# A change to a kernel

A Trainium2 kernel in Tile for eight cores. Each change is traced through the code before it is run; then its result is given, and at the end why.

## The inputs

From the reference program:

~~~python
kernel_name = 'mk_early_fusion_d1_tok_img256_r4_e97e09'
~~~

The reference program's inputs, by name, type and shape, before any split over the cores:

~~~text
x: bfloat16 [32, 1, 224, 224]
txt: bfloat16 [32, 32, 64]
L0_tok_W: bfloat16 [64, 64]
L0_tok_b: bfloat16 [64]
L0_attn_Wq: bfloat16 [64, 64]
L0_attn_bq: bfloat16 [64]
L0_attn_Wk: bfloat16 [64, 64]
L0_attn_bk: bfloat16 [64]
L0_attn_Wv: bfloat16 [64, 64]
L0_attn_bv: bfloat16 [64]
L0_ffn_router_w1: bfloat16 [64, 32]
L0_ffn_router_b1: bfloat16 [32]
L0_ffn_router_w2: bfloat16 [32, 6]
L0_ffn_router_b2: bfloat16 [6]
L0_ffn_expert_w1: bfloat16 [6, 64, 64]
L0_ffn_expert_b1: bfloat16 [6, 64]
L0_ffn_expert_w2: bfloat16 [6, 64, 64]
L0_ffn_expert_b2: bfloat16 [6, 64]
L0_ffn_expert_w3: bfloat16 [6, 64, 64]
L0_ffn_expert_b3: bfloat16 [6, 64]
~~~

## The kernel

This version passes the check below.

~~~python
import numpy as np
import ml_dtypes
from concourse import bass, mybir
from concourse.libnrt import PhysicalAddress, get_dma_mask_from_physical, logical_to_physical_core_id
F32 = mybir.dt.float32
BF = mybir.dt.bfloat16
ACTF = mybir.ActivationFunctionType
ALU = mybir.AluOpType
AX = mybir.AxisListType
I32 = mybir.dt.int32
ENG = mybir.EngineType
D = 64
NT = 7
TP = 117
TOK = NT * TP
TW = 832
NP = 480
EPS = 1e-5
BLK = ((0, 4), (4, 7))
N_RANKS = 8
T_A = (50.0 / 64.0) ** 8
T_C = (20.0 / 8.0) ** 2
def input_shard_spec():
    ax = ("core_a", "core_b", "hbm")
    return {"x": (ax, None, None, None), "txt": (ax, None, None)}
def _consts():
    eye = np.eye(128, dtype=np.float32)
    c = np.zeros((128, 256), np.float32)
    c[:64, 0:64] = c[:64, 64:128] = np.eye(64) - 1.0 / 64
    c[:64, 128:192] = c[:64, 192:256] = np.eye(64)
    one = np.zeros((128, 2), np.float32)
    one[:64, 0] = one[64:, 1] = 1.0 / 64
    tie = np.zeros((128, 12), np.float32)
    tie[96, :] = np.tile((5 - np.arange(6)) * 2e-6, 2)
    return np.concatenate([eye, c, one, tie, np.ones((128, 128))], axis=1).astype(ml_dtypes.bfloat16)
def _spread():
    m = np.zeros((128, 2, 3, 2, 64), np.float32)
    for h in range(2):
        for e in range(6):
            m[64 * h + e, h, e // 2, e % 2, :] = 1.0
    return m.reshape(128, 768).astype(ml_dtypes.bfloat16)
def _peers(arm):
    rank = arm.logical % N_RANKS
    base = arm.logical - rank
    phys = [logical_to_physical_core_id(base + r, arm.node_id_4) for r in range(N_RANKS)]
    dst = PhysicalAddress.from_phys(phys[0], node_id=arm.node_id_4)
    masks = [get_dma_mask_from_physical(p, phys[0]) for p in phys]
    return rank, dst, masks
def kernel(tc, ins, outs):
    nc = tc.nc
    out = outs[0]
    names = {k.replace("L0_", ""): v for k, v in ins.items()}
    act = nc.scalar.activation
    dve = nc.vector
    mm = nc.tensor.matmul
    with (
        tc.sbuf_pool(name="wts", bufs=1) as wp,
        tc.sbuf_pool(name="data", bufs=1) as dp,
        tc.sbuf_pool(name="small", bufs=2) as sp,
        tc.psum_pool(name="pss", bufs=2) as pss,
        tc.psum_pool(name="pso", bufs=1) as pso,
        tc.psum_pool(name="psb", bufs=2) as psb,
        tc.psum_pool(name="psa", bufs=1) as psa,
    ):
        turn = [0]
        def gps(name, tag="b"):
            if tag == "any":
                tag = "abbc"[turn[0] % 4]
                turn[0] += 1
            pool = pss if tag == "s" else psb if tag == "b" else psa
            return pool.tile([128, 512], F32, name=name, tag=tag)
        nc.scalar.preload_act_table_set("natural_log_exp_and_others")
        x_sb = dp.tile([112, 8 * 224], BF, name="x_sb")
        nc.sync.dma_start(
            out=x_sb[:],
            in_=names["x"][:, :, :, :].rearrange("b c (h p) w -> (b c h) (p w)", p=8),
        )
        cst = wp.tile([128, 526], BF, name="cst")
        ctab = nc.inline_tensor(_consts(), name="ctab")
        nc.scalar.dma_start(out=cst[:], in_=ctab[:, :])
        ident = cst[:, 0:128]
        Cm = cst[0:64, 128:192]
        CmD = cst[0:64, 128:256]
        I64 = cst[0:64, 0:64]
        I64D = cst[0:64, 256:384]
        mean1 = cst[:, 384:386]
        w_qkv = wp.tile([64, 5, 64], BF, name="w_qkv")
        for j in (3, 4):
            nc.scalar.dma_start(out=w_qkv[:, j, :], in_=names["tok_W"][:, :])
        WD = w_qkv[:, 3:5, :].rearrange("d a k -> d (a k)")
        txt_sb = dp.tile([128, 64], BF, name="txt_sb")
        nc.sync.dma_start(out=txt_sb[:], in_=names["txt"][:, :, :].rearrange("b n d -> (b n) d"))
        bcol = wp.tile([64, 3], BF, name="bcol")
        for j, n in enumerate(("tok_b", "attn_bv", "attn_bq")):
            nc.gpsimd.dma_start(out=bcol[:, j : j + 1], in_=names[n][:].unsqueeze(1))
        for j, n in enumerate(("attn_Wq", "attn_Wk", "attn_Wv")):
            nc.sync.dma_start(out=w_qkv[:, j, :], in_=names[n][:, :])
        Wq, Wk, Wv = (w_qkv[:, j, :] for j in range(3))
        bds = wp.tile([128, 5, 128], BF, name="bds")
        dve.memset(bds[:], 0.0)
        wcbd, wbd, cbd, abd, wr1 = (bds[:, j, :] for j in range(5))
        xpT = dp.tile([128, 2, TW], BF, name="xpT")
        dve.memset(xpT[:], 0.0)
        epst = wp.tile([128, 1], F32, name="epst")
        dve.memset(epst[:], EPS)
        xh = [dp.tile([128, TW], BF, name=f"xh{q}") for q in range(2)]
        sqs = [dp.tile([128, TW], BF, name=f"sq{q}") for q in range(2)]
        xc = [dp.tile([128, TW], BF, name=f"xc{q}") for q in range(2)]
        V = [dp.tile([128, NT, 2, 65], BF, name=f"V{q}") for q in range(2)]
        G = [dp.tile([128, 2, TOK], BF, name=f"G{q}") for q in range(2)]
        adj = dp.tile([128, TOK], BF, name="adj")
        nc.gpsimd.memset(adj[:], 0.0)
        xadd = dp.tile([128, 1], F32, name="xadd")
        nc.gpsimd.memset(xadd[:], 0.0)
        xk1 = dp.tile([128, TW], BF, name="xk1")
        wv2 = wp.tile([128, 128], BF, name="wv2")
        nc.gpsimd.memset(wv2[:], 0.0)
        for q in range(2):
            nc.gpsimd.memset(xh[q][:, TOK:TW], 0.0)
            nc.gpsimd.memset(xc[q][:, TOK:TW], 0.0)
            nc.gpsimd.memset(sqs[q][:, TOK:TW], 0.0)
            nc.gpsimd.memset(V[q][:, :, :, 64:65], 1.0)
            nc.gpsimd.memset(G[q][:], 0.0)
            if q == 0:
                w1raw = wp.tile([64, 416], BF, name="w1raw")
                nc.gpsimd.dma_start(
                    out=w1raw[:, 0:384].rearrange("d (e h) -> d e h", e=6),
                    in_=names["ffn_expert_w1"][:, :, :].rearrange("e d h -> d e h"),
                )
                nc.gpsimd.dma_start(out=w1raw[:, 384:416], in_=names["ffn_router_w1"][:, :])
        w1p = wp.tile([128, 2, 384], BF, name="w1p")
        nc.gpsimd.memset(w1p[:], 0.0)
        w2bd = wp.tile([128, 3, 128], BF, name="w2bd")
        nc.gpsimd.memset(w2bd[:], 0.0)
        wr2 = wp.tile([128, 12], BF, name="wr2")
        nc.gpsimd.memset(wr2[:], 0.0)
        b3bd = wp.tile([128, 2, 2, 64], BF, name="b3bd")
        nc.gpsimd.memset(b3bd[:], 0.0)
        b3r = wp.tile([128, 64], BF, name="b3r")
        nc.gpsimd.memset(b3r[:], 0.0)
        b2bd = wp.tile([128, 3, 130], BF, name="b2bd")
        nc.gpsimd.memset(b2bd[:], 0.0)
        w2v = names["ffn_expert_w2"][:, :, :].rearrange("(k s) h f -> s h k f", s=2)
        for s in range(2):
            nc.sync.dma_start(out=w2bd[64 * s : 64 * s + 64, :, 64 * s : 64 * s + 64], in_=w2v[s])
        w3 = wp.tile([128, 3, 64], BF, name="w3")
        nc.sync.dma_start(
            out=w3[:], in_=names["ffn_expert_w3"][:, :, :].rearrange("(k s) f o -> (s f) k o", s=2)
        )
        b12 = wp.tile([128, 6], BF, name="b12")
        for j, n in enumerate(("ffn_expert_b1", "ffn_expert_b2")):
            nc.gpsimd.dma_start(
                out=b12[:, 3 * j : 3 * j + 3],
                in_=names[n][:, :].rearrange("(k s) h -> (s h) k", s=2),
            )
        br1 = wp.tile([64, 1], BF, name="br1")
        for s in range(2):
            nc.sync.dma_start(out=wr2[32 * s : 32 * s + 32, 6 * s : 6 * s + 6], in_=names["ffn_router_w2"][:, :])
            nc.gpsimd.dma_start(out=br1[32 * s : 32 * s + 32, :], in_=names["ffn_router_b1"][:].unsqueeze(1))
            nc.sync.dma_start(out=b3r[64 * s : 64 * s + 6, :], in_=names["ffn_expert_b3"][:, :])
            nc.sync.dma_start(out=wr2[64:65, 6 * s : 6 * s + 6], in_=names["ffn_router_b2"][:].unsqueeze(0))
        nc.sync.dma_start(out=wr2[96:97, :], in_=ctab[96:97, 386:398])
        def per_block(shape, name, n=4):
            return [dp.tile(shape, BF, name=f"{name}{j}") for j in range(n)]
        P = per_block([128, NT, 2, NP], "P", 2)
        h2T = per_block([128, NP], "h2T")
        sq2 = per_block([128, NP], "sq2")
        xh2 = per_block([128, NP], "xh2")
        rh = per_block([128, NP], "rh")
        wT = per_block([128, NP], "wT")
        wt = per_block([128, 4, 2, 64], "wt")
        wbc = per_block([128, 2, 3, NP], "wbc", 2)
        h1 = per_block([128, 2, 3, NP], "h1")
        h2w = per_block([128, 2, 3, NP], "h2w")
        for j in range(4):
            lo, hi = BLK[j % 2]
            n = (hi - lo) * TP
            if j < 2:
                nc.gpsimd.memset(P[j][:, :, :, n : n + 12], 0.0)
            for t in (h2T, sq2, wT):
                nc.gpsimd.memset(t[j][:, n : n + 12], 0.0)
            nc.gpsimd.memset(h2w[j][:, :, :, n : n + 12], 0.0)
            nc.gpsimd.memset(rh[j][0:64, n : n + 12], 0.0)
            nc.gpsimd.memset(rh[j][64:97, :], 1.0)
            nc.gpsimd.memset(wt[j][:], 0.0)
        spread = wp.tile([128, 2, 3, 128], BF, name="spread")
        stab = nc.inline_tensor(_spread(), name="stab")
        nc.sync.dma_start(out=spread[:].rearrange("p h k c -> p (h k c)"), in_=stab[:, :])
        h2r = {g: dp.tile([128, 2, 3, NP], BF, name=f"h2r{g}") for g in (2, 3)}
        mine, every = [], []
        for q in range(2):
            for j, (lo, hi) in enumerate(BLK):
                mine.append(dp.tile([128, 2, (hi - lo) * 64], BF, name=f"mine{q}{j}"))
                every.append(dp.tile([128, N_RANKS, 2 * (hi - lo) * 64], BF, name=f"every{q}{j}"))
                nc.gpsimd.memset(mine[-1][96:128], 0.0)
        ps = gps("ps_w", "any")
        mm(ps[:, 0:64], lhsT=WD, rhs=Cm, start=True, stop=True)
        mm(ps[:, 64:128], lhsT=WD, rhs=I64, start=True, stop=True)
        mm(ps[:, 128:192], lhsT=CmD, rhs=I64, start=True, stop=True)
        for s in range(2):
            r = slice(64 * s, 64 * s + 64)
            dve.tensor_copy(out=bds[r, 0:3, r], in_=ps[r, 0:192].rearrange("p (a b) -> p a b", a=3))
        ps = gps("ps_b", "any")
        mm(ps[:, 0:1], lhsT=CmD, rhs=bcol[:, 0:1], start=True, stop=True)
        mm(ps[:, 1:2], lhsT=I64D, rhs=bcol[:, 0:1], start=True, stop=True)
        mm(ps[:, 2:3], lhsT=I64D, rhs=bcol[:, 0:1], start=True, stop=False)
        mm(ps[:, 2:3], lhsT=I64D, rhs=bcol[:, 1:2], start=False, stop=True)
        bias = wp.tile([128, 4], F32, name="bias")
        dve.tensor_copy(out=bias[:, 0:3], in_=ps[:, 0:3])
        def attn_weights():
            ps = gps("ps_a1", "s")
            mm(ps[0:64, 0:64], lhsT=Wq, rhs=I64, start=True, stop=True)
            mm(ps[0:64, 64:128], lhsT=Wk, rhs=Cm, start=True, stop=True)
            mm(ps[0:64, 128:192], lhsT=Wv, rhs=I64, start=True, stop=True)
            qkT = wp.tile([64, 3, 2, 64], BF, name="qkT")
            dve.tensor_copy(
                out=qkT[:],
                in_=ps[0:64, 0:192].rearrange("p (a b) -> p a b", a=3).unsqueeze(2).to_broadcast([64, 3, 2, 64]),
            )
            qD, kD, vD = (qkT[:, a].rearrange("p a b -> p (a b)") for a in range(3))
            ps = gps("ps_a2", "s")
            mm(ps[:, 0:64], lhsT=qD, rhs=qkT[:, 1, 0, :], start=True, stop=True)
            mm(ps[:, 64:65], lhsT=kD, rhs=bcol[:, 2:3], start=True, stop=True)
            mm(ps[:, 128:192], lhsT=vD, rhs=I64, start=True, stop=True)
            dve.tensor_scalar(bias[:, 3:4], ps[:, 64:65], 0.125, None, op0=ALU.mult)
            for s in range(2):
                r = slice(64 * s, 64 * s + 64)
                dve.tensor_scalar(abd[r, r], ps[r, 0:64], 0.125, None, op0=ALU.mult)
                dve.tensor_copy(out=wv2[r, r], in_=ps[r, 128:192])
            am = wp.tile([64, 3, 64], BF, name="am")
            dve.tensor_scalar(am[:, 0, :], ps[0:64, 0:64], 0.125, None, op0=ALU.mult)
            ps = gps("ps_n1", "s")
            mm(ps[0:64, 0:64], lhsT=am[:, 0, :], rhs=am[:, 0, :], start=True, stop=True)
            dve.tensor_copy(out=am[:, 1, :], in_=ps[0:64, 0:64])
            ps = gps("ps_n2", "s")
            mm(ps[0:64, 0:64], lhsT=am[:, 1, :], rhs=am[:, 1, :], start=True, stop=True)
            dve.tensor_copy(out=am[:, 2, :], in_=ps[0:64, 0:64])
            bsq = wp.tile([64, 64], F32, name="bsq")
            rr = wp.tile([64, 2], F32, name="rr")
            dve.tensor_tensor(out=bsq[:], in0=am[:, 2, :], in1=am[:, 2, :], op=ALU.mult)
            dve.tensor_reduce(out=rr[:, 0:1], in_=bsq[:], axis=AX.X, op=ALU.add)
            dve.tensor_tensor(out=rr[:, 1:2], in0=bias[0:64, 3:4], in1=bias[0:64, 3:4], op=ALU.mult)
            rb = wp.tile([64, 2], BF, name="rb")
            dve.tensor_copy(out=rb[:], in_=rr[:])
            ps = gps("ps_n3", "s")
            mm(ps[:, 0:2], lhsT=cst[0:64, 398:526], rhs=rb[:], start=True, stop=True)
            ok = wp.tile([1, 2], F32, name="ok")
            dve.tensor_scalar(ok[:, 0:1], ps[0:1, 0:1], T_A, None, op0=ALU.is_le)
            dve.tensor_scalar(ok[:, 1:2], ps[0:1, 1:2], T_C, None, op0=ALU.is_le)
            flag = wp.tile([1, 1], I32, name="flag")
            dve.tensor_tensor(out=flag[:], in0=ok[:, 0:1], in1=ok[:, 1:2], op=ALU.mult)
            return flag
        flag = attn_weights()
        idv = ident[0:112, 0:112].rearrange("k (q h c) -> k q h c", q=2, h=2)
        xv = x_sb[:].rearrange("k (p w c) -> k w p c", p=8, c=8)
        xw = dp.tile([112, 28, 64], BF, name="xw")
        xwv = xw[:].rearrange("k w (p c) -> k w p c", c=8)
        for q4 in range(4):
            sl = slice(7 * q4, 7 * q4 + 7)
            eng = (dve.tensor_copy, nc.scalar.copy, dve.tensor_copy, dve.tensor_copy)[q4]
            eng(out=xwv[:, sl], in_=xv[:, sl])
        for q4 in range(4):
            ps = gps("ps_t", "any")
            for i in range(NT):
                for h in range(2):
                    mm(
                        ps[64 * h : 64 * h + 64, 56 * i : 56 * i + 56], lhsT=xw[:, 7 * q4 + i, :],
                        rhs=idv[:, :, h, :], start=True, stop=True,
                    )
            ov = xpT[:, :, 0:TOK].rearrange("k q (i p) -> k i q p", p=TP)[:, :, :, 0:112]
            ov = ov.rearrange("k i q (p r) -> k i q p r", r=4)[:, :, :, :, q4]
            iv = ps[:, 0:392].rearrange("k (i q p) -> k i q p", i=7, q=2)
            if q4 % 2:
                dve.tensor_copy(out=ov, in_=iv)
            else:
                nc.scalar.copy(out=ov, in_=iv)
        ps = gps("ps_txt", "any")
        idt = ident.rearrange("k (q h c) -> k q h c", q=2, h=2)
        for h in range(2):
            mm(ps[64 * h : 64 * h + 64, 0:64], lhsT=txt_sb[:], rhs=idt[:, :, h, :], start=True, stop=True)
        pv = ps[:, 0:64].rearrange("k (q n) -> k q n", q=2)
        ov = xpT[:, :, 0:TOK].rearrange("k q (i p) -> k q p i", p=TP)
        for q in range(2):
            dve.tensor_scalar(
                ov[:, q, 112:116, :], pv[:, q, 0:28].rearrange("k (p i) -> k p i", i=7),
                bias[:, 1:2], None, op0=ALU.subtract,
            )
        dve.tensor_scalar(ov[:, :, 116, 0:4], pv[:, :, 28:32], bias[:, 1:2], None, op0=ALU.subtract)
        bf = wp.tile([128, 10], F32, name="bf")
        def ffn_weights():
            ps = gps("ps_f1")
            mm(ps[:, 0:416], lhsT=CmD, rhs=w1raw[:], start=True, stop=True)
            for s in range(2):
                r = slice(64 * s, 64 * s + 64)
                dve.tensor_copy(out=w1p[r, s, :], in_=ps[r, 0:384])
                dve.tensor_copy(out=wr1[r, 32 * s : 32 * s + 32], in_=ps[r, 384:416])
            nc.gpsimd.tensor_copy(out=bf[:, 0:3], in_=b12[:, 0:3])
            nc.gpsimd.tensor_scalar(bf[:, 3:6], b12[:, 3:6], -1.0, None, op0=ALU.mult)
            nc.gpsimd.tensor_copy(out=bf[0:64, 6:7], in_=br1[:])
            nc.gpsimd.tensor_copy(out=bf[:, 7:10], in_=b12[:, 3:6])
            yield
            for s in range(2):
                r = slice(64 * s, 64 * s + 64)
                for h in range(2):
                    nc.gpsimd.tensor_copy(out=b2bd[r, :, s + 64 * h], in_=b12[r, 3:6])
            b2f = b2bd[:].rearrange("p k c -> p (k c)")
            ps = gps("ps_b3")
            for k in range(3):
                mm(ps[:, 0:64], lhsT=b2f[:, 128 * k : 128 * k + 128], rhs=w3[:, k, :], start=(k == 0), stop=(k == 2))
            for h in range(2):
                r = slice(64 * h, 64 * h + 64)
                dve.tensor_tensor(out=b3bd[r, 0, h, :], in0=ps[r, 0:64], in1=b3r[r, :], op=ALU.add)
                nc.gpsimd.tensor_copy(out=b3bd[r, 1, h, :], in_=b3r[r, :])
            yield
        def embed(ps, q, j, wpatch, wtxt, more):
            lo, hi = BLK[j]
            src = xpT[:, q, lo * TP : hi * TP].rearrange("k (i p) -> k i p", p=TP)
            dst = ps[:, 0 : (hi - lo) * TP].rearrange("k (i p) -> k i p", p=TP)
            mm(dst[:, :, 0:112], lhsT=wpatch, rhs=src[:, :, 0:112], start=True, stop=False, skip_group_check=True)
            mm(dst[:, :, 112:TP], lhsT=wtxt, rhs=src[:, :, 112:TP], start=False, stop=not more, skip_group_check=True)
        def rstd_of(st, nt, pool=False):
            lnv = sp.tile([128, 14], F32, name="lnv", tag="lnv")
            act(lnv[0:TP, 0 : 2 * nt], st, ACTF.Ln, bias=epst[0:TP])
            rs = sp.tile([128, NT, 128], BF, name="rs", tag="rs")
            if pool:
                r1 = sp.tile([128, 14], F32, name="rs1", tag="rs1")
                act(r1[0:TP, 0 : 2 * nt], lnv[0:TP, 0 : 2 * nt], ACTF.Exp, scale=-0.5)
                nc.gpsimd.tensor_copy(
                    out=rs[0:TP, 0:nt, :].rearrange("k i (h d) -> k (i h) d", h=2),
                    in_=r1[0:TP, 0 : 2 * nt].unsqueeze(2).to_broadcast([TP, 2 * nt, 64]),
                )
                return rs
            act(
                rs[0:TP, 0:nt, :].rearrange("k i (h d) -> k (i h) d", h=2),
                lnv[0:TP, 0 : 2 * nt].unsqueeze(2).to_broadcast([TP, 2 * nt, 64]), ACTF.Exp, scale=-0.5,
            )
            return rs
        def bcast_mul(dst, src, rs, nt, tag):
            ps = gps("ps_bc", tag)
            for i in range(nt):
                mm(ps[:, i * TP : (i + 1) * TP], lhsT=rs[0:TP, i, :], rhs=ident[0:TP, 0:TP], start=True, stop=True)
            dve.tensor_tensor(out=dst, in0=src, in1=ps[:, 0 : nt * TP], op=ALU.mult)
        def cols(t, i):
            return t[:, i * TP : i * TP + (TP if i == 3 else 128)], TP if i == 3 else 128
        def prep(q):
            tag = "b" if q else "any"
            sq = sqs[q]
            rs = [None, None]
            for j, (lo, hi) in enumerate(BLK):
                sl = slice(lo * TP, hi * TP)
                ps = gps("ps_e", tag)
                embed(ps, q, j, wcbd, cbd, False)
                if q == 0 and j == 0:
                    act(xc[q][:, sl], ps[:, 0 : (hi - lo) * TP], ACTF.Identity, bias=bias[:, 0:1])
                else:
                    dve.tensor_scalar(xc[q][:, sl], ps[:, 0 : (hi - lo) * TP], bias[:, 0:1], None, op0=ALU.add)
                dve.tensor_tensor(out=sq[:, sl], in0=xc[q][:, sl], in1=xc[q][:, sl], op=ALU.mult)
                yield
            for j, (lo, hi) in enumerate(BLK):
                st = gps("ps_st", tag)
                for i in range(lo, hi):
                    lt, m = cols(sq, i)
                    mm(st[0:m, 2 * (i - lo) : 2 * (i - lo) + 2], lhsT=lt, rhs=mean1, start=True, stop=True)
                rs[j] = rstd_of(st[0:TP, 0 : 2 * (hi - lo)], hi - lo, q == 1)
                yield
            for j, (lo, hi) in enumerate(BLK):
                sl = slice(lo * TP, hi * TP)
                bcast_mul(xh[q][:, sl], xc[q][:, sl], rs[j], hi - lo, tag)
                if q == 1:
                    end = slice(lo * TP, hi * TP if j == 0 else TW)
                    nc.gpsimd.tensor_scalar(xk1[:, end], xh[q][:, end], xadd[:, 0:1], None, op0=ALU.add)
                yield
            for j, (lo, hi) in enumerate(BLK):
                sl = slice(lo * TP, hi * TP)
                ps = gps("ps_g", tag)
                n = (hi - lo) * TP
                mm(ps[:, 0:n], lhsT=abd, rhs=xh[q][:, sl], start=True, stop=True)
                if q == 0:
                    act(G[q][0:64, 0, sl], ps[0:64, 0:n], ACTF.Identity, bias=bias[0:64, 3:4])
                    dve.tensor_scalar(G[q][64:128, 1, sl], ps[64:128, 0:n], bias[64:128, 3:4], None, op0=ALU.add)
                else:
                    for h in range(2):
                        r = slice(64 * h, 64 * h + 64)
                        dve.scalar_tensor_tensor(
                            out=G[q][r, h, sl], in0=ps[r, 0:n], scalar=bias[r, 3:4], in1=adj[r, sl],
                            op0=ALU.add, op1=ALU.add,
                        )
                yield
        def values(q):
            tag = "b" if q else "any"
            for j, (lo, hi) in enumerate(BLK):
                ps = gps("ps_v", tag)
                for i in range(lo, hi):
                    lt, m = cols(xh[q], i)
                    mm(ps[0:m, 128 * (i - lo) : 128 * (i - lo) + 128], lhsT=lt, rhs=wv2[:], start=True, stop=True)
                dve.tensor_copy(
                    out=V[q][0:TP, lo:hi, :, 0:64],
                    in_=ps[0:TP, 0 : 128 * (hi - lo)].rearrange("k (i h d) -> k i h d", h=2, d=64),
                )
                yield
        def shift(q):
            for j, (lo, hi) in enumerate(BLK):
                mx = sp.tile([128, 4, 2, 2], F32, name="mx", tag="mx")
                for i in range(lo, hi):
                    for h in range(2):
                        for c, (a, b) in enumerate(BLK):
                            ps = gps("ps_m", "any")
                            mm(
                                ps[0:TP, 0 : (b - a) * TP], lhsT=G[q][:, h, i * TP : (i + 1) * TP],
                                rhs=xh[q][:, a * TP : b * TP], start=True, stop=True,
                            )
                            n = (b - a) * TP
                            keys = [(0, n)] if c == 0 else [(0, TP - 1), (TP, 2 * TP - 1), (2 * TP, 3 * TP - 1)]
                            for z, (u, v) in enumerate(keys):
                                t = mx[0:TP, i - lo, h, c : c + 1]
                                if z == 0:
                                    dve.tensor_reduce(out=t, in_=ps[0:TP, u:v], axis=AX.X, op=ALU.max)
                                else:
                                    t2 = sp.tile([128, 1], F32, name="t2", tag="t2")
                                    dve.tensor_reduce(out=t2[0:TP], in_=ps[0:TP, u:v], axis=AX.X, op=ALU.max)
                                    dve.tensor_tensor(out=t, in0=t, in1=t2[0:TP], op=ALU.max)
                m1 = sp.tile([128, 4, 2], F32, name="mxx", tag="mxx")
                dve.tensor_reduce(out=m1[0:TP, 0 : hi - lo], in_=mx[0:TP, 0 : hi - lo], axis=AX.X, op=ALU.max)
                mw = sp.tile([128, 4, 2, 64], BF, name="mw", tag="mw")
                dve.tensor_scalar(
                    mw[0:TP, 0 : hi - lo], m1[0:TP, 0 : hi - lo].unsqueeze(3).to_broadcast([TP, hi - lo, 2, 64]),
                    -1.0 / 64, None, op0=ALU.mult,
                )
                ps = gps("ps_mb", "any")
                for i in range(hi - lo):
                    mm(
                        ps[:, i * TP : (i + 1) * TP], lhsT=mw[0:TP, i].rearrange("k h d -> k (h d)"),
                        rhs=ident[0:TP, 0:TP], start=True, stop=True,
                    )
                dve.tensor_copy(out=adj[:, lo * TP : hi * TP], in_=ps[:, 0 : (hi - lo) * TP])
            if q == 0:
                for h in range(2):
                    r = slice(64 * h, 64 * h + 64)
                    dve.tensor_tensor(out=G[q][r, h, :], in0=G[q][r, h, :], in1=adj[r, :], op=ALU.add)
                dve.tensor_scalar(xh[q][:], xh[q][:], 1.0, None, op0=ALU.add)
                dve.memset(adj[:], 0.0)
            else:
                dve.memset(xadd[:], 1.0)
        def scores(q, j, ki):
            lo, hi = BLK[j]
            n = (hi - lo) * TP
            for h in range(2):
                S = gps("S", "s")
                mm(
                    S[:, 0:n], lhsT=(xk1 if q else xh[0])[:, ki * TP : ki * TP + 128], rhs=G[q][:, h, lo * TP : hi * TP],
                    start=True, stop=True,
                )
                act(P[j][0:TP, ki, h, 0:n], S[0:TP, 0:n], ACTF.Exp)
        def attend(q, j, ki, O):
            lo, hi = BLK[j]
            kn = TP if ki < 4 else TP - 1
            for h in range(2):
                for i in range(hi - lo):
                    mm(
                        O[:, h, 65 * i : 65 * i + 65], lhsT=P[j][0:kn, ki, h, i * TP : i * TP + 128],
                        rhs=V[q][0:kn, ki, h, :], start=(ki == 0 and i == 0), stop=(ki == NT - 1),
                        skip_group_check=True,
                    )
        def post(g, O):
            q, j = g // 2, g % 2
            lo, hi = BLK[j]
            nt = hi - lo
            n = nt * TP
            ov = O[0:TP, :, 0 : 65 * nt].rearrange("k h (i d) -> k i h d", d=65)
            rd = sp.tile([128, 4, 2], F32, name="rd", tag="rd")
            dve.reciprocal(rd[0:TP, 0:nt], ov[:, :, :, 64])
            ao = sp.tile([128, 4, 2, 64], BF, name="ao", tag="ao")
            dve.tensor_tensor(
                out=ao[0:TP, 0:nt], in0=ov[:, :, :, 0:64],
                in1=rd[0:TP, 0:nt].unsqueeze(3).to_broadcast([TP, nt, 2, 64]), op=ALU.mult,
            )
            yield
            ps = gps("ps_h", "a")
            embed(ps, q, j, wbd, ident, True)
            for i in range(nt):
                mm(
                    ps[:, i * TP : (i + 1) * TP], lhsT=ao[0:TP, i].rearrange("k h d -> k (h d)"),
                    rhs=ident[0:TP, 0:TP], start=False, stop=True, skip_group_check=True,
                )
            dve.tensor_scalar(h2T[g][:, 0:n], ps[:, 0:n], bias[:, 2:3], None, op0=ALU.add)
            yield
            ps = gps("ps_c", "a")
            mm(ps[:, 0:n], lhsT=cbd, rhs=h2T[g][:, 0:n], start=True, stop=True)
            act(sq2[g][:, 0:n], ps[:, 0:n], ACTF.Square)
            yield
            st = gps("ps_st2", "a")
            m = 2 * nt
            for i in range(nt):
                mm(st[:, 2 * i : 2 * i + 2], lhsT=sq2[g][:, i * TP : i * TP + 128], rhs=mean1, start=True, stop=True)
            rs = rstd_of(st[0:TP, 0:m], nt, g < 2)
            yield
            bcast_mul(xh2[g][:, 0:n], h2T[g][:, 0:n], rs, nt, "a")
            yield
            ps = gps("ps_r1", "c")
            mm(ps[:, 0:n], lhsT=wr1, rhs=xh2[g][:, 0:n], start=True, stop=True)
            dve.tensor_scalar(rh[g][0:64, 0:n], ps[0:64, 0:n], bf[0:64, 6:7], 0.0, op0=ALU.add, op1=ALU.max)
            yield
            ps = gps("ps_r2", "c")
            for i in range(nt):
                mm(ps[:, 12 * i : 12 * i + 12], lhsT=rh[g][0:97, i * TP : i * TP + 128], rhs=wr2[0:97, :], start=True, stop=True)
            l0 = ps[0:TP, 0 : 6 * m].rearrange("k (t e) -> k t e", e=6)
            def r3(nm):
                return sp.tile([128, 8, 6], F32, name=nm, tag=nm)[0:TP, 0:m]
            def r2(nm):
                return sp.tile([128, 8], F32, name=nm, tag=nm)[0:TP, 0:m]
            def bc6(ap):
                return ap.unsqueeze(2).to_broadcast([TP, m, 6])
            m1, l, ex, l2, m2 = r2("m1"), r3("l"), r3("ex"), r3("l2"), r2("m2")
            msk, s1, e2, s2 = r3("msk"), r2("s1"), r3("e2"), r2("s2")
            dve.tensor_reduce(out=m1, in_=l0, axis=AX.X, op=ALU.max)
            dve.tensor_tensor(out=l, in0=l0, in1=bc6(m1), op=ALU.subtract)
            act(ex, l, ACTF.Exp)
            dve.tensor_scalar(l2, l, 0.0, -1e30, op0=ALU.is_ge, op1=ALU.mult)
            dve.tensor_tensor(out=l2, in0=l2, in1=l, op=ALU.add)
            dve.tensor_reduce(out=m2, in_=l2, axis=AX.X, op=ALU.max)
            yield
            dve.tensor_tensor(out=msk, in0=l, in1=bc6(m2), op=ALU.is_ge)
            dve.tensor_reduce(out=s1, in_=ex, axis=AX.X, op=ALU.add)
            dve.reciprocal(s1, s1)
            dve.scalar_tensor_tensor(out=ex, in0=ex, scalar=-1.0, in1=bc6(s1), op0=ALU.add, op1=ALU.mult)
            act(e2, ex, ACTF.Exp)
            yield
            dve.tensor_tensor(out=e2, in0=e2, in1=msk, op=ALU.mult)
            dve.tensor_reduce(out=s2, in_=e2, axis=AX.X, op=ALU.add)
            dve.reciprocal(s2, s2)
            dve.tensor_tensor(
                out=wt[g][0:TP, 0:nt, :, 0:6], in0=e2.rearrange("k (i h) e -> k i h e", h=2),
                in1=s2.rearrange("k (i h) -> k i h", h=2).unsqueeze(3).to_broadcast([TP, nt, 2, 6]), op=ALU.mult,
            )
            yield
            ps = gps("ps_wt", "c")
            for i in range(nt):
                mm(
                    ps[:, i * TP : (i + 1) * TP], lhsT=wt[g][0:TP, i].rearrange("k h e -> k (h e)"),
                    rhs=ident[0:TP, 0:TP], start=True, stop=True,
                )
            dve.tensor_copy(out=wT[g][:, 0:n], in_=ps[:, 0:n])
            if g < 2:
                wd = tc.dram_tile([2, 6, n], BF, name=f"wd{g}")
                for h in range(2):
                    nc.sync.dma_start(out=wd[h], in_=wT[g][64 * h : 64 * h + 6, 0:n])
                for s in range(2):
                    src = wd[:].rearrange("h (k s) n -> s h k n", s=2)[s]
                    nc.sync.dma_start(out=wbc[g][64 * s : 64 * s + 64, :, :, 0:n], in_=src.partition_broadcast(64))
            yield
        def experts1(g):
            lo, hi = BLK[g % 2]
            n = (hi - lo) * TP
            tag = "s" if g == 3 else "b"
            for k in range(3):
                for h in range(2):
                    ps = gps("ps_f", tag)
                    mm(ps[:, 0:n], lhsT=w1p[:, h, 128 * k : 128 * k + 128], rhs=xh2[g][:, 0:n], start=True, stop=True)
                    if g == 0 or (g == 1 and h == 0):
                        dve.tensor_scalar(
                            h1[g][:, h, k, 0:n], ps[:, 0:n], bf[:, k : k + 1], 0.0, op0=ALU.add, op1=ALU.max
                        )
                    else:
                        act(h1[g][:, h, k, 0:n], ps[:, 0:n], ACTF.Relu, bias=bf[:, k : k + 1])
                yield
        def experts2(g):
            lo, hi = BLK[g % 2]
            n = (hi - lo) * TP
            tag = "s" if g == 3 else "b"
            for k in range(3):
                for h in range(2):
                    ps = gps("ps_f2", tag)
                    mm(ps[:, 0:n], lhsT=w2bd[:, k, :], rhs=h1[g][:, h, k, 0:n], start=True, stop=True)
                    act(h2r[g][:, h, k, 0:n], ps[:, 0:n], ACTF.Relu, bias=bf[:, 7 + k : 8 + k])
                yield
        def finish(g):
            q, j = g // 2, g % 2
            lo, hi = BLK[j]
            nt = hi - lo
            n = nt * TP
            for k in range(3):
                for h in range(2):
                    ps = gps("ps_f2")
                    if g < 2:
                        mm(ps[:, 0:n], lhsT=w2bd[:, k, :], rhs=h1[g][:, h, k, 0:n], start=True, stop=True)
                        dve.scalar_tensor_tensor(
                            out=h2w[g][:, h, k, 0:n], in0=ps[:, 0:n], scalar=bf[:, 3 + k : 4 + k],
                            in1=wbc[g][:, h, k, 0:n], op0=ALU.max, op1=ALU.mult,
                        )
                    else:
                        mm(ps[:, 0:n], lhsT=spread[:, h, k, :], rhs=wT[g][:, 0:n], start=True, stop=True)
                        dve.tensor_tensor(
                            out=h2w[g][:, h, k, 0:n], in0=h2r[g][:, h, k, 0:n], in1=ps[:, 0:n], op=ALU.mult
                        )
                    yield
            Y = gps("Y")
            for i in range(nt):
                o = Y[:, 128 * i : 128 * i + 128]
                sl = slice(i * TP, i * TP + 128)
                mm(o, lhsT=h2T[g][:, sl], rhs=ident, start=(i == 0), stop=False, skip_group_check=True)
                mm(o, lhsT=wT[g][:, sl], rhs=b3bd[:, g // 2].rearrange("p h d -> p (h d)"), start=False, stop=False, skip_group_check=True)
                for h in range(2):
                    for k in range(3):
                        mm(
                            o[:, 64 * h : 64 * h + 64], lhsT=h2w[g][:, h, k, sl], rhs=w3[:, k, :],
                            start=False, stop=(k == 2), skip_group_check=True,
                        )
            act(
                mine[g][0:TP].rearrange("p h (i d) -> p i h d", d=64),
                Y[0:TP, 0 : 128 * nt].rearrange("p (i h d) -> p i h d", h=2, d=64), ACTF.Copy,
            )
            yield
        spid = nc.sync.partition_id()
        def send_all():
            for arm in tc.SwitchCoreId([ENG.Pool], n=256):
                rank, dst, masks = _peers(arm)
                for g in range(4):
                    cc.remote_dma(
                        every[g][:, rank, :], mine[g][:].rearrange("p h f -> p (h f)"), remote_sem=cc.sems[g],
                        pid=dst.pnc, routing_id=dst.rid, dma_engine_mask=masks[rank],
                    )
                if rank == 0:
                    for g in range(4):
                        cc.wait_inc(cc.sems[g], sum(m.bit_count() for m in masks), acquire=[every[g][:]])
        def store_all():
            ov = out[:, :, :].rearrange("(r a) t d -> r a (t d)", a=4)
            for case in tc.Switch({ENG.SP: spid}, n=N_RANKS):
                if case != 0:
                    continue
                for g in range(4):
                    q, j = g // 2, g % 2
                    lo, hi = BLK[j]
                    pn = TP if j == 0 else TP - 1
                    w = 64 * (hi - lo)
                    for h in range(2):
                        base = ov[:, 2 * q + h, :]
                        o = bass.AP(
                            tensor=base.tensor, offset=base.offset + 64 * lo,
                            ap=[[448, pn], [4 * 816 * 64, N_RANKS], [1, w]],
                        )
                        nc.sync.dma_start(out=o, in_=every[g][0:pn, :, h * w : h * w + w])
        def run(gen, steps):
            for _ in range(steps):
                if next(gen, "end") == "end":
                    return
        def chain(*gens):
            for g in gens:
                yield from g
        with tc.manual_schedule(engines={ENG.SP}):
            with tc.collective(
                replica_groups=[list(range(N_RANKS))], shared_outs=[e[:] for e in every], sems=4
            ) as cc:
                for _ in prep(0):
                    pass
                unsafe = nc.values_load(flag[:], min_val=0, max_val=1) < 1
                with tc.If(unsafe, preferred_fallthrough_block=False):
                    shift(0)
                    for _ in prep(1):
                        pass
                    shift(1)
                for _ in values(0):
                    pass
                lead = chain(prep(1), values(1), ffn_weights())
                for g in range(4):
                    q, j = g // 2, g % 2
                    O = pso.tile([128, 2, 512], F32, name="O", tag="o")
                    for ki in range(NT):
                        scores(q, j, ki)
                        attend(q, j, ki, O)
                        run(lead, 2)
                    lead = chain(lead, post(g, O), experts1(g))
                    if g > 1:
                        lead = chain(lead, experts2(g))
                    if g > 0:
                        lead = chain(lead, finish(g - 1))
                    run(lead, 100)
                for _ in finish(3):
                    pass
                send_all()
            store_all()
~~~

## The check

Each version is built for the chip and then run in the instruction-level simulator with its race detector on. The run must end, and the outputs must be finite and agree with the reference within bounds. A version can fail by a data race, a semaphore race, a deadlock, NaN or inf, wrong values, a read of memory that it has not written, or a refusal by the build. The simulator fills memory that was never written with NaN and refuses most reads of bytes that still belong to an earlier tile. Tile gives a tile its slot at its first write; tiles of one tag take their slots in the order in which the code first writes them, while other ready work may be reordered; a deadlock over slots is found when the kernel is built.

## Change 1, to the kernel above

~~~diff
--- before.py
+++ after.py
@@ -361,7 +361,7 @@
                 for i in range(lo, hi):
                     lt, m = cols(sq, i)
                     mm(st[0:m, 2 * (i - lo) : 2 * (i - lo) + 2], lhsT=lt, rhs=mean1, start=True, stop=True)
-                rs[j] = rstd_of(st[0:TP, 0 : 2 * (hi - lo)], hi - lo, q == 1)
+                rs[j] = rstd_of(st[0:TP, 0 : 2 * (hi - lo)], hi - lo)
                 yield
             for j, (lo, hi) in enumerate(BLK):
                 sl = slice(lo * TP, hi * TP)
@@ -650,8 +650,12 @@
             with tc.collective(
                 replica_groups=[list(range(N_RANKS))], shared_outs=[e[:] for e in every], sems=4
             ) as cc:
-                for _ in prep(0):
-                    pass
+                p0, p1, fw = prep(0), prep(1), ffn_weights()
+                for n0, n1 in ((4, 0), (1, 2), (1, 0), (2, 2)):
+                    run(p0, n0)
+                    run(p1, n1)
+                run(p0, 9)
+                run(fw, 1)
                 unsafe = nc.values_load(flag[:], min_val=0, max_val=1) < 1
                 with tc.If(unsafe, preferred_fallthrough_block=False):
                     shift(0)
@@ -660,7 +664,7 @@
                     shift(1)
                 for _ in values(0):
                     pass
-                lead = chain(prep(1), values(1), ffn_weights())
+                lead = chain(p1, values(1), fw)
                 for g in range(4):
                     q, j = g // 2, g % 2
                     O = pso.tile([128, 2, 512], F32, name="O", tag="o")
~~~

### Trace

1. The diff, hunk by hunk.
 - Hunk 1: `rstd_of(..., q == 1)` loses its third argument, so `prep(1)` no longer takes the `pool=True` path. It touches tags "lnv", "rs" and "rs1".
 - Hunk 2: `for _ in prep(0): pass` becomes an interleave of `p0` and `p1`, then one step of `fw`, all before `values_load(flag)` and the `If`. It touches PSUM tags a, b, c and SBUF `xc[1]`, `sqs[1]`, `w1p`, `wr1`, `bf`.
 - Hunk 3: `lead` chains the partly run `p1` and `fw` in place of fresh generators.

2. Yields of `prep`: embed j=0,1 (steps 1, 2), statistics j=0,1 (3, 4), `bcast_mul` j=0,1 (5, 6), G j=0,1 (7, 8). The schedule is (4,0), (1,2), (1,0), (2,2), then `run(p0, 9)`. p0 runs steps 1-4; p0 step 5 with p1 steps 1-2; p0 step 6; p0 steps 7-8 with p1 steps 3-4. `run(p0, 9)` meets "end" and returns. p1 stands after step 4, with both its `rs` tiles written and unread. `fw` stands after its first yield.

3. Do the `rs` slots deadlock? Pool `sp` has bufs=2, tag "rs". p0 writes rs A and B at steps 3-4, read at steps 5-6. p1 writes rs C and D at steps 3-4, after p0 steps 5-6 in code order. C takes A's slot once its readers are done, and D takes B's. Then p1 holds C and D until its steps 5-6. The next `rs` writer is `post(0)`, unless the `If` body writes one.

4. The `If` body calls a fresh `prep(1)`: `for _ in prep(1)`. That body allocates two `rs` tiles at its own steps 3-4, while C and D still await readers `bcast_mul` in `p1` steps 5-6, which come after the `If` in `lead`. Both slots are held. The first `rs` write inside the `If`, call it E, needs the release of C. C's release depends on all its accessors, and the last of these are the matmuls of p1 step 5, traced after the `If`.

5. Can those matmuls be moved ahead of the `If`? The language text says an `If` schedules everything inside as a discrete unit, with no interleaving with outside instructions. p1 step 5 would have to precede the whole block. It writes `xh[1]`, by `bcast_mul(xh[q][:, sl], xc[q][:, sl], ...)`, and the `If` body also writes and reads `xh[1]`, earlier in program order. So step 5's product must follow the `If` body by write-after-write. The matmuls of step 5 alone write only a PSUM tile `ps_bc` and read rs and `ident`.

6. Could only the matmuls move? Step 5's `ps_bc` takes tag "b" (psb, bufs=2). Tiles of one tag are first written in code order, and the `If` body's `prep(1)` also allocates tag "b" tiles for `ps_e`, `ps_st`, `ps_bc`, `ps_g`. p1's later `ps_bc` is behind them in the tag order, so its matmul cannot go before the `If`. The cycle then is: E waits for C's slot; C waits for p1 step 5's matmuls; those wait for the tag "b" tiles inside the `If`, which come after E.

7. Was this absent before? In the passing code `prep(0)` consumed both its `rs` tiles before the `If`, and the later `prep(1)` started after it, so no `rs` tile was live across the block. The "lnv" tag (bufs=2) is written and read within each `rstd_of`, so it is not held. The new code alone leaves `rs` live across the block.

8. Remaining places. `xc[1]` is written before the `If` with identical data, and rewritten inside with the same values: harmless. `p1` steps 5-6 and 7-8 read `xadd` and `adj` after the `If`, so the shifted values would still be used. The G step for q=1 still lies after the block.
 `fw` step 1 allocates `ps_f1` with default tag "b", in bounds at 416 of 512 columns, and its reads `w1raw`, `b12`, `br1` are written by earlier DMAs. `bf` is allocated before `ffn_weights`. `run(lead, 2)` merely reaches its later steps sooner: `xh[1]`, `xk1`, `V[1]` and `G[1]` are finished within the first group's fourteen steps.
 Dropping the pool path uses the direct `Exp` into bf16 `rs`, as p0 does, from a broadcast read of `lnv`. It is legal, and it removes only one Pool copy.

9. The weighing: the one fault found is the `rs` ring of two slots, both filled by the suspended `p1` when the conditional's own `prep(1)` asks for two more. It does not depend on the flag's runtime value, since slots are assigned at build for both paths. The forecast is a slot deadlock found when the kernel is built. The remaining doubt is how the slot allocator treats tiles live across an `If`.

Verdict before the run: it deadlocks (chance of passing: 6 in 100).

### Result

The version deadlocked.

~~~text
concourse.bass_interp.DeadlockException: Deadlock detected!
Tile rs_720 (needed by I-509, BassTileConditionalBlock from kernel.py::660) is waiting for a slot of tag 'rs' (without tag= or offset=, a tile's tag is its name) of pool 'small' (bufs=2); all of that tag's slots are held by rs_475, rs_483.
If the tiles on a line above must be live at the same time, raise bufs= for their tag or give some of them another tag.
Core 0, ins I-942, InstMatmult from kernel.py::395 deadlocked waiting for instruction I-701, InstTensorScalarPtr from kernel.py::440 to complete in instruction I-942
Core 0, ins I-942, InstMatmult from kernel.py::395 deadlocked waiting for instruction I-911, InstMatmult from kernel.py::408 to start in instruction I-942
Core 0, ins I-943, InstMatmult from kernel.py::395 deadlocked waiting for instruction I-701, InstTensorScalarPtr from kernel.py::440 to complete in instruction I-943
Core 0, ins I-943, InstMatmult from kernel.py::395 deadlocked waiting for instruction I-942, InstMatmult from kernel.py::395 to start in instruction I-943
Core 0, ins I-943, InstMatmult from kernel.py::395 deadlocked waiting for instruction I-911, InstMatmult from kernel.py::408 to start in instruction I-943
Core 0, ins I-944, InstMatmult from kernel.py::395 deadlocked waiting for instruction I-943, InstMatmult from kernel.py::395 to start in instruction I-944
Core 0, ins I-945, InstMatmult from kernel.py::395 deadlocked waiting for instruction I-701, InstTensorScalarPtr from /opt
~~~

## Trying a fix

Step 4 found it: rs_720, needed by I-509, the tc.If block at line 660, is E; rs_475 and rs_483 are the suspended p1's C and D. The conditional's prep(1) needs its own tag. The 395, 408 and 440 lines show matmuls waiting on values inside that block.

~~~diff
--- before.py
+++ after.py
@@ -319,8 +319,8 @@
             mm(dst[:, :, 0:112], lhsT=wpatch, rhs=src[:, :, 0:112], start=True, stop=False, skip_group_check=True)
             mm(dst[:, :, 112:TP], lhsT=wtxt, rhs=src[:, :, 112:TP], start=False, stop=not more, skip_group_check=True)
-        def rstd_of(st, nt, pool=False):
+        def rstd_of(st, nt, pool=False, rtag="rs"):
             lnv = sp.tile([128, 14], F32, name="lnv", tag="lnv")
             act(lnv[0:TP, 0 : 2 * nt], st, ACTF.Ln, bias=epst[0:TP])
-            rs = sp.tile([128, NT, 128], BF, name="rs", tag="rs")
+            rs = sp.tile([128, 4, 128], BF, name="rs", tag=rtag)
             if pool:
                 r1 = sp.tile([128, 14], F32, name="rs1", tag="rs1")
@@ -343,5 +343,5 @@
         def cols(t, i):
             return t[:, i * TP : i * TP + (TP if i == 3 else 128)], TP if i == 3 else 128
-        def prep(q):
+        def prep(q, rtag="rs"):
             tag = "b" if q else "any"
             sq = sqs[q]
@@ -362,5 +362,5 @@
                     lt, m = cols(sq, i)
                     mm(st[0:m, 2 * (i - lo) : 2 * (i - lo) + 2], lhsT=lt, rhs=mean1, start=True, stop=True)
-                rs[j] = rstd_of(st[0:TP, 0 : 2 * (hi - lo)], hi - lo)
+                rs[j] = rstd_of(st[0:TP, 0 : 2 * (hi - lo)], hi - lo, rtag=rtag)
                 yield
             for j, (lo, hi) in enumerate(BLK):
@@ -660,5 +660,5 @@
                 with tc.If(unsafe, preferred_fallthrough_block=False):
                     shift(0)
-                    for _ in prep(1):
+                    for _ in prep(1, "rsu"):
                         pass
                     shift(1)
~~~

The conditional's two rstd tiles take tag rsu, so p1 may keep both rs slots across the block. No caller passes nt above 4, so the shape shrinks from 7 to 4 rows: two tags cost 4096 bytes per partition against 3584 before. No other rotating tile stays unread across the If, and p1 resumes from identical xc[1] values. An unseen scheduling cycle is the remaining risk, a small one. Chance of passing: 90 in 100.

The patched version passed the check.

The run confirms that separate tags for the two live pairs of tiles end the deadlock; the patched version was not run on a chip. The patch cures the fault for the check and gives up none of the change. The smaller shape was not tested alone. "needs its own tag" is too strong: the message also offers "raise bufs=". Of "waiting on values", the wait for line 408 is only "to start", which is order.

## Why change 1 failed

The deciding rule is that a tile keeps its slot until its last use is done, and that a conditional is scheduled as one unit. A reader traced after the block, and held there by the order of another tag, cannot free a slot for a tile born inside it. The check states that a slot is given at the first write and that tiles of one tag are first written in code order; the message shows the two slots still held. Before the change, `prep(0)` had consumed its tiles ahead of the `If`, and the later `prep(1)` began after it.

On a chip. The build stops while the instructions are being ordered, so no program exists and nothing reaches a chip.

The trace in hindsight. Steps 2 to 6 decided it: the step counts, the two held tiles, the fresh `prep(1)` and the tag "b" order all hold. Step 8 says the removed path "removes only one Pool copy"; it is one per `rstd_of` call, hence two per `prep(1)`. Step 6 says of the tag "b" tiles inside the `If` that they "come after E"; the two `ps_e` and the first `ps_st` of the block's `prep(1)`, and the tag "b" tiles of `shift(0)`, come before E. Neither bears on the outcome. The doubt left in step 9, how tiles live across an `If` are treated, is settled: they keep their slots, and the patched version passes once the block's tiles have slots of their own.

To carry over. When tiles are written before a Tile conditional and read after it, as by a suspended generator, count for each pool tag the tiles whose readers lie after the block, and add the most tiles of that tag that the block itself holds live at one time. If the sum exceeds `bufs` and the late readers cannot precede the block, the slots deadlock.
